# A change to a kernel

A Trainium2 kernel in raw Bass for eight cores. Each change is traced through the code before it is run; then its result is given, and at the end why.

## The inputs

From the reference program:

~~~python
kernel_name = 'mk_decoder_preln_d1_seqx_r4_006ba0'
~~~

The reference program's inputs, by name, type and shape, before any split over the cores:

~~~text
x: float32 [32, 128, 512]
ctx_512: float32 [32, 128, 128]
L0_attn_W_in: float32 [512, 1536]
L0_attn_b_in: float32 [1536]
L0_attn_W_out: float32 [512, 512]
L0_attn_b_out: float32 [512]
L0_attn_gamma: float32 [512]
L0_attn_beta: float32 [512]
L0_ffn_W_r: float32 [8, 512]
L0_ffn_b_r: float32 [8]
L0_ffn_W1: float32 [2048, 512]
L0_ffn_b1: float32 [2048]
L0_ffn_W2: float32 [512, 2048]
L0_ffn_b2: float32 [512]
L0_ffn_A1: float32 [8, 8, 512]
L0_ffn_B1: float32 [8, 2048, 8]
L0_ffn_A2: float32 [8, 8, 2048]
L0_ffn_B2: float32 [8, 512, 8]
~~~

## The kernel

This version passes the check below. Parts that the changes do not touch are left out, as marked.

~~~python
from contextlib import ExitStack
import numpy as np
import concourse.bass as bass
from concourse import mybir
F32 = mybir.dt.float32
F16 = mybir.dt.float16
ALU = mybir.AluOpType
ACT = mybir.ActivationFunctionType
AX = mybir.AxisListType
NCORES = 8
P = 128
BATCH, S, D = 32, 128, 512
ROWS = BATCH // NCORES
GB = 2
NG = ROWS // GB
T = GB * S
KC = D // P
# ... lines 18 to 43 left out
    def __init__(self, sem, per_group, by=1):
        self.sem, self.per_group, self.by = sem, per_group, by
    def count(self, g, k=None):
        k = self.per_group if k is None else k
        return g * (self.per_group * self.by) + k * self.by
class Chain:
    def __init__(self, eng, sig):
        self.eng, self.sig, self.g, self.n = eng, sig, 0, 0
    def begin(self, g):
        self.g, self.n = g, 0
# ... lines 54 to 61 left out
def build(nc, x_d, keys_d, ctx_d, kconst_d, w_in_d, cols_d, b_kv_d, w_out_d, b_out_d,
          a1r_d, b_r_d, w1t_d, w2t_d, b2_d, b1t_d, a2t_d, b2t_d, rope_d, kd_d, out_d):
    ctx = ExitStack()
    with ctx:
# ... lines 66 to 101 left out
        X = sb("X", [P, NG, GB, D])
        stat = sb("stat", [P, NG, GB, 6])
        mv = sb("mv", [P, NG, 3, GB, 2])
        nrm = sb("nrm", [P, NG, 11, GB])
# ... lines 106 to 120 left out
        ss = sb("ss", [P, NG, GB, 2])
        wn = sb("wn", [P, NG, GB])
        acol = sb("acol", [P, NG, GB, KC])
        bqa = sb("bqa", [P, NG, GB, KC])
# ... lines 125 to 161 left out
        both = sb("both", [P, GB])
# ... lines 163 to 211 left out
        x_in = [sem(f"x{g}_loaded") for g in range(NG)]
# ... lines 213 to 236 left out
        y_ps = sig("y_in_psum", GB)
        x1_rdy = sig("x1_ready", GB)
# ... lines 239 to 264 left out
        h3_lo = sig("h3T_low", GB)
        u1_ps = sig("u1_in_psum", GB)
        top_rdy = sig("top_logits_ready", 1)
        rho_rdy = sig("rho_ready", 2 * GB)
        zz_rdy = sig("z_parts_ready", 1)
        zT_ps = sig("zT_in_psum", 1)
        zT_rdy = sig("zT_ready", 1)
        drho_rdy = sig("rho_diagonal_ready", GB)
        rho_ps = sig("rho_rows_in_psum", 1)
        rhoB_rdy = sig("rho_rows_ready", 1)
        dve_s1 = sig("vector_step_stats1", GB)
        dve_l1 = sig("vector_step_l1", GB)
        dve_rot = sig("vector_step_rotation", 7 * GB)
        dve_s2 = sig("vector_step_stats2", GB)
        dve_x = sig("vector_step_x", 29 - GB)
        pool_n1 = sig("pool_step_norm1", NORM_STEPS)
        pool_l1 = sig("pool_step_l1", 2 * GB)
        pool_x = sig("pool_step_x", 2 * GB)
        f1_ps = sig("hidden1_in_psum", FC)
        h1_rdy = sig("hidden1_ready", FC)
        f2_ps = sig("hidden2_in_psum", FC)
        h2_rdy = sig("hidden2_ready", FC)
        t2_rdy = sig("weighted2_ready", FC)
        t2_hi = sig("weighted2_high", FC)
        t2_lo = sig("weighted2_low", FC)
        hs_rdy = sig("hidden_sum_ready", FC)
        hs_hi = sig("hidden_sum_high", FC)
        hs_lo = sig("hidden_sum_low", FC)
        s_a2f = sem("adapter_down_in_fp32_loaded")
        u2_used = sig("u2_product_done", FC)
        us_ps = sig("u2_and_us_in_psum", 1)
        z2_rdy = sig("z2_parts_ready", 1)
        z2T_ps = sig("z2T_in_psum", 1)
        z2T_rdy = sig("z2T_ready", 1)
        yf_ps = sig("ffn_out_in_psum", GB)
        b2_added = sig("b2_added", GB)
        out_rdy = sig("out_ready", GB)
        out_st = sig("out_stored", GB, 16)
        dve_ff = sig("vector_step_ffn", 9)
        w_in_v = w_in_d.rearrange("(k p) n -> p k n", p=P)
        w1_v = w1t_d.rearrange("(k p) n -> p k n", p=P)
        w2_v = w2t_d.rearrange("(c p) n -> p c n", p=P)
        pieces = []
        for k in range(KC):
            pieces.append(([((0, P), w_in_v[:, k, D:])], (2 * D,), w_in[:, 0, k, D:], w_in[:, 1, k, D:], SW))
        for k in range(KC):
            pieces.append(([((0, P), w_in_v[:, k, 0:D])], (D,), w_in[:, 0, k, 0:D], w_in[:, 1, k, 0:D], SW))
        pieces.append(([((0, P), w_out_d.rearrange("(k p) n -> p k n", p=P))], (KC, D), w_out[:, 0], w_out[:, 1], SW))
        pieces.append(([((0, ER), b1t_d), ((ER, P), b1t_d)], (F,), lb1h[:, :], lb1l[:, :], LORA_SCALE * SW))
        pieces.append(([((0, P), a1r_d.rearrange("(k p) n -> p k n", p=P))], (KC, U1W), a1r[:, :, 0, :], a1r[:, :, 1, :], SW))
        pieces.append(([((0, ER), b2t_d), ((ER, P), b2t_d)], (D,), lb2h[:, :], lb2l[:, :], LORA_SCALE * SW))
        pieces.append(([((0, P), a2t_d.rearrange("(c p) n -> p c n", p=P))], (FC, ER), a2[:, :, 0, :], a2[:, :, 1, :], SW))
        for k in range(KC):
            pieces.append(([((0, P), w1_v[:, k, :])], (F,), w1[:, 0, k, :], w1[:, 1, k, :], SW))
        for k in range(KC):
            pieces.append(([((0, P), w2_v[:, 4 * k:4 * k + 4, :])], (4, D), w2[:, 0, 4 * k:4 * k + 4, :], w2[:, 1, 4 * k:4 * k + 4, :], SW))
        n_pieces = len(pieces)
        W_OUT = 2 * KC
        BEFORE_W2 = n_pieces - KC
        POOL_PIECES = [W_OUT + 1, W_OUT + 5]
        slot_of = [0, 1, 2, 3, 5, 6, 7, 8, 4, 13, 9, 10, 11, 4, 12, 13, 12, 14, 15, 4, 14]
        def staged(i, rows=P):
            shape = pieces[i][1]
            place, first, _ = stages[slot_of[i]]
            v = places[place][0:rows, first:first + int(np.prod(shape))]
            return v.rearrange("p (a n) -> p a n", a=shape[0]) if len(shape) == 2 else v
        def stage_count(i):
            return 16 * sum(len(pieces[j][0]) for j in range(i + 1) if slot_of[j] == slot_of[i])
        def split_before(i):
            place, first, n = stages[slot_of[i]]
            return max((j + 1 for j in range(i) for q, f, m in [stages[slot_of[j]]]
                        if q == place and f < first + n and first < f + m), default=0)
        def wait_split(eng, n):
            by_pool = sum(i < n for i in POOL_PIECES)
            if n > by_pool:
                eng.wait_ge(s_lo, n - by_pool)
            if by_pool:
                eng.wait_ge(s_lo_p, by_pool)
        block = ctx.enter_context(nc.Block())
        @block.sync
# ... lines 345 to 351 stand in the diff
                    sp.dma_start(staged(i)[r0:r1], src).then_inc(s_stage[slot_of[i]], 16)
            def spread_keys(g):
                for a in range(2):
                    for i, part in enumerate((0, 0, 1)):
                        at = a * SLOT + i * DH
                        sp.dma_start(kx[at:at + DH, :, :, a, :],
                                     kd_d[part, g * GB:(g + 1) * GB].rearrange("b (g d) t -> d b g t", d=DH)).then_inc(kx_in.sem, 16)
            def store_max(g, b):
                sp.wait_ge(mT_rdy.sem, mT_rdy.count(g, b + 1))
                for a in range(2):
                    for i in range(2):
                        at = a * SLOT + 3 * DH + i
                        sp.dma_start(QxT[g][b][at:at + 1, :, :], mT[a * PAIRS:(a + 1) * PAIRS, b, i, :]).then_inc(mT_in[b].sem, 16)
            sp.dma_start(rope[:, :, :], rope_d).then_inc(s_rope, 16)
            sp.dma_start(X[:, 0, :, :], x_d[0:GB].rearrange('b s d -> s b d')).then_inc(x_in[0], 16)
            sp.dma_start(cols[:, :], cols_d).then_inc(s_cols, 16)
            load_piece(0)
            load_piece(1)
            load_piece(2)
            sp.wait_ge(s_const, N_CONST)
            sp.dma_start(bias_stage[0:2, :], b_kv_d.rearrange('(h n) -> h n', h=2)).then_inc(s_bias, 16)
            sp.dma_start(bias_stage[2:3, :], b_out_d.unsqueeze(0)).then_inc(s_bias, 16)
            sp.dma_start(bias_stage[32:34, :], b_kv_d.rearrange('(h n) -> h n', h=2)).then_inc(s_bias, 16)
            sp.dma_start(bias_stage[34:35, :], b_out_d.unsqueeze(0)).then_inc(s_bias, 16)
            sp.dma_start(bias_stage[64:66, :], b_kv_d.rearrange('(h n) -> h n', h=2)).then_inc(s_bias, 16)
            sp.dma_start(bias_stage[66:67, :], b_out_d.unsqueeze(0)).then_inc(s_bias, 16)
            sp.dma_start(bias_stage[96:98, :], b_kv_d.rearrange('(h n) -> h n', h=2)).then_inc(s_bias, 16)
            load_piece(3)
            sp.dma_start(X[:, 1, :, :], x_d[GB:2 * GB].rearrange('b s d -> s b d')).then_inc(x_in[1], 16)
            sp.dma_start(bias_stage[98:99, :], b_out_d.unsqueeze(0)).then_inc(s_bias, 16)
            load_piece(4)
            load_piece(5)
            load_piece(6)
            load_piece(7)
            load_piece(W_OUT)
            sp.dma_start(keys[:, :, :], keys_d.rearrange('b n t -> n b t')).then_inc(s_kc, 16)
            load_piece(W_OUT + 1)
            load_piece(10)
            load_piece(11)
            load_piece(12)
            sp.wait_ge(s_khi, 1)
            sp.wait_ge(s_klo, 1)
            sp.dma_start(kd_d.rearrange('a b n t -> n a b t'), khl[:, :, :, :]).then_inc(s_kd, 16)
            sp.dma_start(kx[48:64, :, :, 0, :], kconst_d).then_inc(s_kconst, 16)
            sp.dma_start(kx[112:128, :, :, 1, :], kconst_d).then_inc(s_kconst, 16)
            sp.wait_ge(s_kd, 16)
            spread_keys(0)
            load_piece(W_OUT + 5)
            load_piece(W_OUT + 6)
            load_piece(W_OUT + 7)
            sp.wait_ge(a_ps.sem, a_ps.count(0))
            sp.dma_start(vst, ctx_d[0:GB].rearrange('b t n -> t b n')).then_inc(v_in.sem, 16)
            sp.dma_start(b2b[:, :], b2_d.partition_broadcast(P)).then_inc(s_rows, 16)
            store_max(0, 0)
            store_max(0, 1)
            load_piece(W_OUT + 8)
            sp.wait_ge(pr_rdy.sem, pr_rdy.count(1, 1))
            sp.dma_start(a2f, a2t_d.rearrange('(c p) n -> p c n', p=P)).then_inc(s_a2f, 16)
            sp.dma_start(brb[:, :], b_r_d.partition_broadcast(P)).then_inc(s_rows, 16)
            sp.wait_ge(st_ps.sem, st_ps.count(0))
            spread_keys(1)
            load_piece(17)
            load_piece(18)
            load_piece(19)
            sp.wait_ge(pv_done.sem, pv_done.count(0))
            sp.dma_start(vst, ctx_d[GB:2 * GB].rearrange('b t n -> t b n')).then_inc(v_in.sem, 16)
            load_piece(20)
            store_max(1, 0)
            store_max(1, 1)
            sp.wait_ge(out_rdy.sem, out_rdy.count(0, 1))
            sp.dma_start(out_d[0], OUT[:, 0, :]).then_inc(out_st.sem, 16)
            sp.wait_ge(out_rdy.sem, out_rdy.count(0, 2))
            sp.dma_start(out_d[1], OUT[:, 1, :]).then_inc(out_st.sem, 16)
            sp.wait_ge(out_rdy.sem, out_rdy.count(1, 1))
            sp.dma_start(out_d[2], OUT[:, 0, :]).then_inc(out_st.sem, 16)
            sp.wait_ge(out_rdy.sem, out_rdy.count(1, 2))
            sp.dma_start(out_d[3], OUT[:, 1, :]).then_inc(out_st.sem, 16)
            sp.wait_ge(out_st.sem, out_st.count(NG - 1))
        @block.gpsimd
        def _(pool):
# ... lines 432 to 451 left out
            def low_weights(i, part=0, parts=1):
                low = pieces[i][3]
                rows, n = low.shape[0], pieces[i][1][0] // parts
                cs = slice(part * n, (part + 1) * n)
                pool.wait_ge(s_hi, i + 1)
                made = pool.tensor_tensor(low[:, cs], staged(i, rows)[:, cs], pieces[i][2][0:rows, cs], ALU.subtract)
                if part == parts - 1:
                    made.then_inc(s_lo_p, 1)
            def norm_scales(g):
                n1.begin(g)
# ... lines 462 to 494 left out
            l1.begin(0)
# ... lines 496 to 498 left out
            low_weights(W_OUT + 1, 0, 4)
            low_weights(W_OUT + 1, 1, 4)
            low_weights(W_OUT + 1, 2, 4)
            xc.begin(0)
            query_norm(0, 0)
            query_norm(0, 1)
            low_weights(W_OUT + 1, 3, 4)
            l1.begin(1)
# ... lines 507 to 509 left out
            low_weights(W_OUT + 5, 0, 4)
            low_weights(W_OUT + 5, 1, 4)
            low_weights(W_OUT + 5, 2, 4)
            low_weights(W_OUT + 5, 3, 4)
# ... lines 514 to 516 left out
            xc.begin(1)
# ... lines 518 to 539 left out
        def _(act):
# ... lines 541 to 543 left out
            def high_weights(i):
                if i in POOL_PIECES:
                    act.wait_ge(s_scaled, POOL_PIECES.index(i) + 1)
                else:
                    act.wait_ge(s_stage[slot_of[i]], stage_count(i))
                act.activation(pieces[i][2], staged(i), ACT.Copy, scale=1.0 if i in POOL_PIECES else pieces[i][4]).then_inc(s_hi, 1)
# ... lines 550 to 600 left out
            def exps(g, b, u):
# ... lines 602 to 609 left out
                elif n == 6:
                    wait_split(act, BEFORE_W2 + 3 if g else W_OUT + 6)
# ... lines 612 to 640 left out
            high_weights(0)
            high_weights(1)
# ... lines 643 to 645 left out
            high_weights(2)
            high_weights(3)
# ... lines 648 to 650 left out
            high_weights(4)
            high_xn(0, 1)
            high_weights(5)
            high_weights(6)
            keep_k(0, 0)
            make_base(0, 0)
            make_base(0, 1)
            kv_norm(0, 0, 0)
            kv_norm(0, 0, 1)
            high_weights(7)
            high_weights(W_OUT)
            high_keys()
            kv_norm(0, 1, 0)
            keep_k(0, 1)
            scale_xn(1, 0)
            scale_weights(W_OUT + 1)
            kv_norm(0, 1, 1)
            scale_xn(1, 1)
            wait_split(act, W_OUT)
            high_xn(1, 0)
            high_xn(1, 1)
            scale_q(0, 0, 0)
            scale_q(0, 0, 1)
            scale_q(0, 0, 2)
            scale_q(0, 0, 3)
            scale_q(0, 1, 0)
            scale_q(0, 1, 1)
            scale_q(0, 1, 2)
            scale_q(0, 1, 3)
            high_weights(W_OUT + 1)
            make_base(1, 0)
            high_weights(10)
            act.wait_ge(s_pconst, N_PCONST)
            act.wait_ge(s_const, N_CONST)
            high_query(0, 0)
            high_weights(11)
            high_weights(12)
            keep_k(1, 0)
            make_base(1, 1)
            kv_norm(1, 0, 0)
            kv_norm(1, 0, 1)
            high_query(0, 1)
            second_queries(0, 0)
            keep_k(1, 1)
            kv_norm(1, 1, 0)
            kv_norm(1, 1, 1)
            scale_weights(W_OUT + 5)
            high_weights(W_OUT + 5)
            second_queries(0, 1)
            high_weights(W_OUT + 6)
            high_weights(W_OUT + 7)
            scale_q(1, 0, 0)
            high_values(0, 0)
            scale_q(1, 0, 1)
            high_values(0, 1)
            scale_q(1, 0, 2)
            scale_q(1, 0, 3)
            exps(0, 0, 0)
            exps(0, 0, 1)
            exps(0, 0, 2)
            exps(0, 0, 3)
            exps(0, 0, 4)
            exps(0, 0, 5)
            exps(0, 0, 6)
            exps(0, 0, 7)
            scale_q(1, 1, 0)
            scale_q(1, 1, 1)
            scale_q(1, 1, 2)
            scale_q(1, 1, 3)
            copy_values(0, 0, 0)
            copy_values(0, 0, 1)
            exps(0, 1, 0)
            exps(0, 1, 1)
            exps(0, 1, 2)
            exps(0, 1, 3)
            exps(0, 1, 4)
            exps(0, 1, 5)
            exps(0, 1, 6)
            exps(0, 1, 7)
            copy_values(0, 1, 0)
            copy_values(0, 1, 1)
            high_weights(W_OUT + 8)
# ... lines 733 to 741 stand in the diff
            gelu(0, 1, H2, f2_ps, h2_rdy, t2_rdy)
            high_hidden(0, 0)
            gelu(0, 3, H1, f1_ps, h1_rdy, hs_rdy)
            gelu(0, 2, H2, f2_ps, h2_rdy, t2_rdy)
            high_hidden(0, 1)
            gelu(0, 4, H1, f1_ps, h1_rdy, hs_rdy)
            gelu(0, 3, H2, f2_ps, h2_rdy, t2_rdy)
            high_hidden(0, 2)
            gelu(0, 5, H1, f1_ps, h1_rdy, hs_rdy)
            gelu(0, 4, H2, f2_ps, h2_rdy, t2_rdy)
            high_hidden(0, 3)
            high_weights(18)
            gelu(0, 6, H1, f1_ps, h1_rdy, hs_rdy)
            gelu(0, 5, H2, f2_ps, h2_rdy, t2_rdy)
            high_hidden(0, 4)
            second_queries(1, 0)
            high_hidden(0, 5)
            gelu(0, 7, H1, f1_ps, h1_rdy, hs_rdy)
            gelu(0, 6, H2, f2_ps, h2_rdy, t2_rdy)
            gelu(0, 8, H1, f1_ps, h1_rdy, hs_rdy)
            gelu(0, 7, H2, f2_ps, h2_rdy, t2_rdy)
            high_query(1, 1)
            high_hidden(0, 6)
            gelu(0, 9, H1, f1_ps, h1_rdy, hs_rdy)
            gelu(0, 8, H2, f2_ps, h2_rdy, t2_rdy)
            gelu(0, 10, H1, f1_ps, h1_rdy, hs_rdy)
            gelu(0, 9, H2, f2_ps, h2_rdy, t2_rdy)
            high_hidden(0, 7)
            high_hidden(0, 8)
            high_values(1, 0)
            high_weights(19)
            high_values(1, 1)
            high_hidden(0, 9)
            gelu(0, 11, H1, f1_ps, h1_rdy, hs_rdy)
            gelu(0, 10, H2, f2_ps, h2_rdy, t2_rdy)
            gelu(0, 12, H1, f1_ps, h1_rdy, hs_rdy)
            gelu(0, 11, H2, f2_ps, h2_rdy, t2_rdy)
            second_queries(1, 1)
            high_hidden(0, 10)
            high_hidden(0, 11)
            gelu(0, 13, H1, f1_ps, h1_rdy, hs_rdy)
            gelu(0, 12, H2, f2_ps, h2_rdy, t2_rdy)
            gelu(0, 14, H1, f1_ps, h1_rdy, hs_rdy)
            gelu(0, 13, H2, f2_ps, h2_rdy, t2_rdy)
            high_hidden(0, 12)
            high_hidden(0, 13)
            gelu(0, 15, H1, f1_ps, h1_rdy, hs_rdy)
            gelu(0, 14, H2, f2_ps, h2_rdy, t2_rdy)
            gelu(0, 15, H2, f2_ps, h2_rdy, t2_rdy)
            high_weights(20)
            high_hidden(0, 14)
            high_hidden(0, 15)
            exps(1, 0, 0)
            exps(1, 0, 1)
            exps(1, 0, 2)
            exps(1, 0, 3)
            exps(1, 0, 4)
            exps(1, 0, 5)
            exps(1, 0, 6)
            exps(1, 0, 7)
            exps(1, 1, 0)
            copy_values(1, 0, 0)
            exps(1, 1, 1)
            exps(1, 1, 2)
            exps(1, 1, 3)
            copy_values(1, 0, 1)
            exps(1, 1, 4)
            exps(1, 1, 5)
            exps(1, 1, 6)
            exps(1, 1, 7)
            copy_values(1, 1, 0)
            copy_values(1, 1, 1)
            high_h3(1, 0)
            high_h3(1, 1)
            router_exps(1)
            act.wait_ge(out_st.sem, out_st.count(0))
            gelu(1, 0, H1, f1_ps, h1_rdy, hs_rdy)
            gelu(1, 1, H1, f1_ps, h1_rdy, hs_rdy)
            gelu(1, 0, H2, f2_ps, h2_rdy, t2_rdy)
            gelu(1, 2, H1, f1_ps, h1_rdy, hs_rdy)
# ... lines 822 to 883 left out
        def _(dve):
# ... lines 885 to 897 left out
            def low_weights(i, part=0, parts=1):
                loads, shape, hi, lo, scale = pieces[i]
                rows, n = lo.shape[0], shape[0] // parts
                cs = slice(part * n, (part + 1) * n)
                dve.wait_ge(s_hi, i + 1)
                low = dve.scalar_tensor_tensor(lo[:, cs], staged(i, rows)[:, cs], scale, hi[0:rows, cs], ALU.mult, ALU.subtract)
                if part == parts - 1:
                    low.then_inc(s_lo, 1)
# ... lines 906 to 967 left out
            def make_x1(g, b):
                dve.wait_ge(y_ps.sem, y_ps.count(g, b + 1))
                dve.wait_ge(base_rdy.sem, base_rdy.count(g, b + 1))
                dve.scalar_tensor_tensor(X[:, g, b, :], Y_B[g][b][:, :], 1.0 / (SQ * SW), X[:, g, b, :], ALU.mult, ALU.add).then_inc(x1_rdy.sem, 1)
            def stats_x1(g, b):
                dve.wait_ge(x1_rdy.sem, x1_rdy.count(g, b + 1))
                stats(st2, g, 1, b, stats2)
# ... lines 975 to 1012 left out
            def make_h3(g, b):
                dve.wait_ge(norm3.sem, norm3.count(g, b + 1))
                dve.tensor_scalar(XN[:, b, :], X[:, g, b, :], mv[:, g, 2, b, 0:1], nrm[:, g, 9, b:b + 1], ALU.subtract, ALU.mult).then_inc(h3_rdy.sem, 1)
            def low_h3(g, b):
                dve.wait_ge(h3_hi.sem, h3_hi.count(g, b + 1))
                bs = slice(b * S, (b + 1) * S)
                dve.scalar_tensor_tensor(h3T[:, 1, :, bs], AB[b][:, :].rearrange("p (k t) -> p k t", k=KC), SX, h3T[:, 0, :, bs], ALU.mult, ALU.subtract).then_inc(h3_lo.sem, 1)
# ... lines 1020 to 1059 left out
            def expert_weights(g):
                dve.wait_ge(rho_rdy.sem, rho_rdy.count(g))
                ff.begin(g)
# ... lines 1063 to 1113 left out
            st1, st2 = (Chain(dve, dve_s1), Chain(dve, dve_s2))
            st1.begin(0)
# ... lines 1116 to 1120 left out
            low_weights(0)
            low_weights(1)
            low_xn(0, 0)
            low_weights(2)
            low_weights(3)
            st1.begin(1)
# ... lines 1127 to 1129 left out
            low_weights(4)
            stats_x(1, 1)
            st1.end()
            low_weights(5)
            turned.begin(0)
# ... lines 1135 to 1137 left out
            low_weights(6)
# ... lines 1139 to 1142 left out
            low_weights(7)
            turn_v(0, 1)
            low_weights(W_OUT)
            turn_k(0, 1)
            multiply_rest(0, 1)
            add_turned(0, 1)
            turned.end()
            multiply_turned(0, 1)
            l1.begin(0)
            make_a(0, 0)
            low_xn(1, 0)
            low_xn(1, 1)
            make_a(0, 1)
            l1.end()
            high_qa(0, 0)
            low_qa(0, 0)
            low_keys()
            high_qa(0, 1)
            low_qa(0, 1)
            make_x1(0, 0)
            st2.begin(0)
            stats_x1(0, 0)
            dve.wait_ge(s_pconst, N_PCONST)
            make_query(0, 0)
            make_x1(0, 1)
            stats_x1(0, 1)
            st2.end()
            xc.begin(0)
            low_query(0, 0)
            low_weights(W_OUT + 2)
            low_weights(W_OUT + 3)
            low_weights(W_OUT + 4)
            turned.begin(1)
            turn_v(1, 0)
            turn_k(1, 0)
            make_query(0, 1)
            add_turned(1, 0)
            multiply_rest(1, 0)
            multiply_turned(1, 0)
            first_queries(0, 0)
            low_query(0, 1)
            take_max(0, 0, 0)
            take_max(0, 0, 1)
            turn_v(1, 1)
            turn_k(1, 1)
            take_max(0, 0, 2)
            take_max(0, 0, 3)
            add_turned(1, 1)
            turned.end()
            take_max(0, 0, 4)
            take_max(0, 0, 5)
            first_queries(0, 1)
            take_max(0, 0, 6)
            take_max(0, 0, 7)
            multiply_rest(1, 1)
            split_max(0, 0)
            take_max(0, 1, 0)
            take_max(0, 1, 1)
            l1.begin(1)
            make_a(1, 0)
            take_max(0, 1, 2)
            multiply_turned(1, 1)
            take_max(0, 1, 3)
            take_max(0, 1, 4)
            take_max(0, 1, 5)
            take_max(0, 1, 6)
            take_max(0, 1, 7)
            make_a(1, 1)
            l1.end()
            split_max(0, 1)
            low_weights(W_OUT + 6)
            high_qa(1, 0)
            low_weights(W_OUT + 7)
            low_qa(1, 0)
            divide_values(0, 0, 0)
            divide_values(0, 0, 1)
            high_qa(1, 1)
            add_attention(0, 0, 0)
            add_attention(0, 0, 1)
            stats_x2(0, 0)
            make_h3(0, 0)
            low_qa(1, 1)
            divide_values(0, 1, 0)
            add_attention(0, 1, 0)
# ... lines 1227 to 1247 stand in the diff
            make_query(1, 0)
            weigh_hidden(0, 0)
            sum_hidden(0, 0)
            stats_x1(1, 1)
            st2.end()
            weigh_hidden(0, 1)
            sum_hidden(0, 1)
            xc.begin(1)
            low_query(1, 0)
            low_sum(0, 0)
            weigh_hidden(0, 2)
            sum_hidden(0, 2)
            first_queries(1, 0)
            low_sum(0, 1)
            weigh_hidden(0, 3)
            sum_hidden(0, 3)
            take_max(1, 0, 0)
            low_sum(0, 2)
            weigh_hidden(0, 4)
            sum_hidden(0, 4)
            take_max(1, 0, 1)
            low_weights(17, 1, 2)
            low_sum(0, 3)
            weigh_hidden(0, 5)
            sum_hidden(0, 5)
            take_max(1, 0, 2)
            low_sum(0, 4)
            make_query(1, 1)
            weigh_hidden(0, 6)
            sum_hidden(0, 6)
            low_sum(0, 5)
            take_max(1, 0, 3)
            weigh_hidden(0, 7)
            take_max(1, 0, 4)
            sum_hidden(0, 7)
            weigh_hidden(0, 8)
            low_sum(0, 6)
            sum_hidden(0, 8)
            take_max(1, 0, 5)
            low_query(1, 1)
            low_sum(0, 7)
            low_sum(0, 8)
            weigh_hidden(0, 9)
            sum_hidden(0, 9)
            take_max(1, 0, 6)
            first_queries(1, 1)
            take_max(1, 0, 7)
            weigh_hidden(0, 10)
            sum_hidden(0, 10)
            low_sum(0, 9)
            take_max(1, 1, 0)
            weigh_hidden(0, 11)
            sum_hidden(0, 11)
            take_max(1, 1, 1)
            low_sum(0, 10)
            take_max(1, 1, 2)
            split_max(1, 0)
            weigh_hidden(0, 12)
            sum_hidden(0, 12)
            take_max(1, 1, 3)
            weigh_hidden(0, 13)
            low_sum(0, 11)
            sum_hidden(0, 13)
            low_sum(0, 12)
            low_sum(0, 13)
            weigh_hidden(0, 14)
            sum_hidden(0, 14)
            weigh_hidden(0, 15)
            sum_hidden(0, 15)
            low_weights(18, 0, 2)
            low_weights(18, 1, 2)
            take_max(1, 1, 4)
            take_max(1, 1, 5)
            take_max(1, 1, 6)
            take_max(1, 1, 7)
            low_sum(0, 14)
            split_max(1, 1)
            low_sum(0, 15)
            low_weights(19, 0, 2)
            low_weights(19, 1, 2)
            low_weights(20, 0, 2)
            low_weights(20, 1, 2)
# ... lines 1330 to 1338 left out
            make_h3(1, 0)
# ... lines 1340 to 1344 left out
            low_h3(1, 0)
            make_h3(1, 1)
            read_router(1, 0)
            output(0, 0, FB[0])
            low_h3(1, 1)
# ... lines 1350 to 1415 left out
        def _(pe):
# ... lines 1417 to 1461 left out
            def project_q(g, c):
                if c % 2 == 0:
                    if g == 0:
                        wait_split(pe, W_OUT)
# ... lines 1466 to 1484 left out
            def project_y(g, b, chunks):
                if chunks[0] == 0:
                    pe.wait_ge(qa_lo.sem, qa_lo.count(g, b + 1))
                    if g == 0:
                        wait_split(pe, W_OUT + 1)
# ... lines 1490 to 1498 left out
                if chunks[-1] == KC - 1:
                    pe.wait_ge(s_bias_lo, 2)
                    mm(Y_B[g][b][:, :], unit16[0:SLOT, 2, :], bias_rows[0:SLOT, :], start=False, stop=True, skip_group_check=True).then_inc(y_ps.sem, 1)
# ... lines 1502 to 1521 left out
            def scores_for_max(g, b, u):
                n = KVH * b + u
                bank = AB[3 + u % 2]
                if u == 0:
                    pe.wait_ge(qxT_a.sem, qxT_a.count(g, b + 1))
                    pe.wait_ge(kx_in.sem, kx_in.count(g))
                    pe.wait_ge(s_kconst, 32)
                    if (g, b) == (0, 0):
                        pe.wait_ge(x1_rdy.sem, x1_rdy.count(0))
                    if (g, b) == (1, 0):
                        pe.wait_ge(h2_rdy.sem, h2_rdy.count(0, 3))
                if u == 4:
                    pe.wait_ge(qxT_b.sem, qxT_b.count(g, b + 1))
                if n >= 2:
                    pe.wait_ge(max_done.sem, max_done.count(g, n - 1))
                for q in range(2):
                    last = mm(bank[:, q * 2 * P:(q + 1) * 2 * P], QxT[g][b][:, 2 * u + q, :],
                              kx[:, b, u, :, :].rearrange("p h t -> p (h t)"), start=True, stop=True)
                last.then_inc(sc_ps.sem, 1)
            def shifted_scores(g, b, u):
                n = KVH * b + u
                if u == 0:
                    pe.wait_ge(mT_in[b].sem, mT_in[b].count(g))
                    pe.wait_ge(qxT_a.sem, qxT_a.count(g))
                    pe.wait_ge(qxT_b.sem, qxT_b.count(g))
                if n >= 2:
                    pe.wait_ge(ex_rdy.sem, ex_rdy.count(g, n - 1))
                for a in range(2):
                    last = mm(AB[1 + u % 2][:, a * 2 * P:(a + 1) * 2 * P], kx[:, b, u, a, :],
                              QxT[g][b][:, 2 * u:2 * u + 2, :].rearrange("p q t -> p (q t)"), start=True, stop=True)
                last.then_inc(st_ps.sem, 1)
            def weigh_values(g, b, h):
                if h == 0:
                    pe.wait_ge(v_rdy.sem, v_rdy.count(g, b + 1))
                    pe.wait_ge(mT_rdy.sem, mT_rdy.count(g))
                if b:
                    pe.wait_ge(ot_rdy.sem, ot_rdy.count(g, h + 1))
                n = KVH * b + HPG * h
                pe.wait_ge(ex_rdy.sem, ex_rdy.count(g, n + HPG))
                for i in range(HPG):
                    last = mm(AB[3 + h][i * 2 * DH:(i + 1) * 2 * DH, :], vf[:, b, HPG * h + i, :], ex[(n + i) % RING], start=True, stop=True, skip_group_check=True)
                last.then_inc(pv_done.sem, 1)
            def turn_values(g, b, h):
                pe.wait_ge(ot_rdy.sem, ot_rdy.count(g, 2 * b + h + 1))
                if h:
                    pe.wait_ge(on_rdy.sem, on_rdy.count(g, 2 * b + 1))
                elif g == 0:
                    if b:
                        pe.wait_ge(a_rdy.sem, a_rdy.count(1))
                    else:
                        pe.wait_ge(kv_used.sem, kv_used.count(1))
                elif b:
                    pe.wait_ge(z2T_rdy.sem, z2T_rdy.count(0))
                else:
                    pe.wait_ge(h2_rdy.sem, h2_rdy.count(0))
                for a in range(2):
                    for q in range(2):
                        at, src = (2 * q + a) * P, (2 * a + q) * P
                        last = pe.transpose(O_B[b][:, at:at + P], OT[h][:, src:src + P], idf[:, :])
                last.then_inc(o_ps.sem, 1)
            def adapter_and_router(g, b):
                pe.wait_ge(h3_lo.sem, h3_lo.count(g, b + 1))
                at = b * 2 * U1W
                bs = slice(b * S, (b + 1) * S)
                for k in range(KC):
                    mm(AB[0][:, at:at + 2 * U1W], h3T[:, 0, k, bs], a1r[:, k, :, :].rearrange("p h w -> p (h w)"),
                       start=(k == 0), stop=False, skip_group_check=True)
                    last = mm(AB[0][:, at:at + U1W], h3T[:, 1, k, bs], a1r[:, k, 0, :], start=False, stop=(k == KC - 1), skip_group_check=True)
                last.then_inc(u1_ps.sem, 1)
            def turn_routing(g):
                pe.wait_ge(zz_rdy.sem, zz_rdy.count(g))
                for k in range(2):
                    for b in range(GB):
                        dst = AB[0][:, 0:T].bitcast(F16)[:, (k * GB + b) * S:(k * GB + b + 1) * S]
                        last = pe.transpose(dst, zz[:, b, k].rearrange("p h e -> p (h e)"), idb[:, :])
                last.then_inc(zT_ps.sem, 1)
                pe.wait_ge(drho_rdy.sem, drho_rdy.count(g))
                for b in range(GB):
                    last = mm(AB[1][:, b * S:(b + 1) * S], ones[:, :], drho[:, b, :], start=True, stop=True)
                last.then_inc(rho_ps.sem, 1)
            def hidden(g, c):
                if c == 0:
# ... lines 1604 to 1610 stand in the diff
                    pe.wait_ge(out_rdy.sem, out_rdy.count(g - 1, 1 if c == 0 else 2))
                cs = slice(c * P, (c + 1) * P)
                for k in range(KC):
                    for xp, wp in PASSES:
                        mm(HB[g][c][:, 0:T], w1[:, wp, k, cs], h3T[:, xp, k, :], start=(k == 0 and (xp, wp) == PASSES[0]), stop=False,
                           skip_group_check=True)
            def adapter_in(g, c, k):
                cs = slice(c * P, (c + 1) * P)
                mm(HB[g][c][:, 0:T], lb1h[:, cs], zT[:, k, :], start=False, stop=False, skip_group_check=True)
                return mm(HB[g][c][:, 0:T], lb1l[:, cs], zT[:, k, :], start=False, stop=True, skip_group_check=True)
            def first_hidden(g, c):
                if c == 0:
                    pe.wait_ge(zT_rdy.sem, zT_rdy.count(g))
                    pe.wait_ge(rhoB_rdy.sem, rhoB_rdy.count(g))
                adapter_in(g, c, 0).then_inc(f1_ps.sem, 1)
            def second_hidden(g, c):
                pe.wait_ge(h1_rdy.sem, h1_rdy.count(g, c + 1))
                adapter_in(g, c, 1).then_inc(f2_ps.sem, 1)
            def down(c, at, hi, lo, first):
                mm(UB[:, at:at + 2 * ER], hi, a2[:, c, :, :].rearrange("p h e -> p (h e)"), start=first, stop=False, skip_group_check=True)
                return mm(UB[:, at:at + ER], lo, a2[:, c, 0, :], start=False, stop=(c == FC - 1), skip_group_check=True)
            def second_down(g, c):
                if g:
                    pe.wait_ge(t2_lo.sem, t2_lo.count(0, c + 1))
                    pe.wait_ge(t2_hi.sem, t2_hi.count(0, c + 1))
                else:
                    pe.wait_ge(t2_rdy.sem, t2_rdy.count(g, c + 1))
                    if c == 0:
                        pe.wait_ge(s_a2f, 16)
                for b in range(GB):
                    bs = slice(b * S, (b + 1) * S)
                    if g:
                        last = down(c, b * 2 * ER, t2s[:, c % 2, 0, bs], t2s[:, c % 2, 1, bs], c == 0 and b == 0)
                    else:
                        last = mm(UB[:, b * 2 * ER:b * 2 * ER + ER], T2[:, c % 2, bs], a2f[:, c, :], start=(c == 0 and b == 0), stop=(c == FC - 1), skip_group_check=True)
                last.then_inc(u2_used.sem, 1)
            def sum_down(g, c):
                pe.wait_ge(hs_lo.sem, hs_lo.count(g, c + 1))
                pe.wait_ge(hs_hi.sem, hs_hi.count(g, c + 1))
                for b in range(GB):
                    bs = slice(b * S, (b + 1) * S)
                    last = down(c, (2 + b) * 2 * ER, hs[:, 0, c, bs], hs[:, 1, c, bs], False)
                if c == FC - 1:
                    last.then_inc(us_ps.sem, 1)
            def width_chunk(b, bank, c):
                for xp, wp in PASSES:
                    mm(bank[:, :], hs[:, xp, c, b * S:(b + 1) * S], w2[:, wp, c, :], start=(c == 0 and (xp, wp) == PASSES[0]), stop=False,
                       skip_group_check=True)
            def width_out(g, b, c):
                if b == 0 and c % KC == 0:
                    wait_split(pe, BEFORE_W2 + c // KC + 1)
                if c == 0:
                    pe.wait_ge(h2_rdy.sem, h2_rdy.count(g, FC - 1 + b))
                if b == 0:
                    pe.wait_ge(hs_hi.sem, hs_hi.count(g, c + 1))
                    pe.wait_ge(hs_lo.sem, hs_lo.count(g, c + 1))
                width_chunk(b, FB[b], c)
            def width_out_last(g, c):
                pe.wait_ge(hs_hi.sem, hs_hi.count(g, c + 1))
                pe.wait_ge(hs_lo.sem, hs_lo.count(g, c + 1))
                for b in range(GB):
                    width_chunk(b, YL[b], c)
            def turn_z2(g):
                pe.wait_ge(z2_rdy.sem, z2_rdy.count(g))
                for b in range(GB):
                    dst = UB[:, 0:GB * S // 2].bitcast(F16)[:, b * S:(b + 1) * S]
                    last = pe.transpose(dst, z2s[:, b].rearrange("p h e -> p (h e)"), idb[:, :])
                last.then_inc(z2T_ps.sem, 1)
            def adapter_up(g, b, bank):
                pe.wait_ge(z2T_rdy.sem, z2T_rdy.count(g))
                mm(bank[:, :], z2T[:, b, :], lb2h[:, :], start=False, stop=False, skip_group_check=True)
                mm(bank[:, :], z2T[:, b, :], lb2l[:, :], start=False, stop=True, skip_group_check=True).then_inc(yf_ps.sem, 1)
            pe.wait_ge(s_pconst, N_PCONST)
            keep_warm(AB[0], WARM_UP[0])
            pe.wait_ge(s_const, N_CONST)
            turn_xn(0, 0)
            turn_xn(0, 1)
            keep_warm(AB[0], WARM_UP[1])
            project_kv(0, 0, 0)
            project_kv(0, 0, 1)
# ... lines 1691 to 1763 left out
            wait_split(pe, W_OUT + 3)
# ... lines 1765 to 2085 left out
~~~

## The check

Each version is built for the chip and then run in the instruction-level simulator with its race detector on. The run must end, and the outputs must be finite and agree with the reference within bounds. A version can fail by a data race, a semaphore race, a deadlock, NaN or inf, wrong values, a read of memory that it has not written, or a refusal by the build. The simulator fills memory that was never written with NaN and refuses most reads of bytes that still belong to an earlier tile.

## Change 1, to the kernel above

~~~diff
--- before.py
+++ after.py
@@ -345,7 +345,7 @@
         def _(sp):
             def load_piece(i):
                 if i >= BEFORE_W2:
-                    sp.wait_ge(x1_rdy.sem, x1_rdy.count(NG - 1))
+                    sp.wait_ge(y_ps.sem, y_ps.count(NG - 1))
                 if split_before(i):
                     wait_split(sp, split_before(i))
                 for (r0, r1), src in pieces[i][0]:
@@ -733,9 +733,9 @@
             high_h3(0, 0)
             high_h3(0, 1)
             router_exps(0)
+            high_weights(17)
             gelu(0, 0, H1, f1_ps, h1_rdy, hs_rdy)
             gelu(0, 1, H1, f1_ps, h1_rdy, hs_rdy)
-            high_weights(17)
             gelu(0, 0, H2, f2_ps, h2_rdy, t2_rdy)
             high_query(1, 0)
             gelu(0, 2, H1, f1_ps, h1_rdy, hs_rdy)
@@ -1227,21 +1227,21 @@
             divide_values(0, 1, 1)
             add_attention(0, 1, 1)
             stats_x2(0, 1)
-            low_weights(W_OUT + 8)
-            make_h3(0, 1)
             low_h3(0, 0)
             make_x1(1, 0)
-            make_x1(1, 1)
+            make_h3(0, 1)
+            low_weights(W_OUT + 8)
+            low_h3(0, 1)
             dve.wait_ge(s_rows, 16 * N_ROWS)
             read_router(0, 0)
-            low_h3(0, 1)
-            st2.begin(1)
-            stats_x1(1, 0)
             read_router(0, 1)
             rank(0)
             route(0)
             xc.end()
             keep_routing(0)
+            make_x1(1, 1)
+            st2.begin(1)
+            stats_x1(1, 0)
             expert_weights(0)
             keep_ratio(0)
             low_weights(17, 0, 2)
@@ -1604,7 +1604,9 @@
                     pe.wait_ge(h3_lo.sem, h3_lo.count(g))
                     if g == 0:
                         wait_split(pe, BEFORE_W2)
-                        pe.wait_ge(x1_rdy.sem, x1_rdy.count(1))
+                        pe.wait_ge(x1_rdy.sem, x1_rdy.count(1, 1))
+                if g == 0 and c == 3:
+                    pe.wait_ge(x1_rdy.sem, x1_rdy.count(1))
                 if c >= 5:
                     pe.wait_ge(h2_rdy.sem, h2_rdy.count(g, {5: 1, 6: 4}.get(c, c - 2)))
                 elif g and c in (0, 3):
~~~

### Trace

1. The diff, hunk by hunk.
 - sync `load_piece`, i >= 17: the wait goes from `x1_rdy` to `y_ps`, both at count 4.
 - scalar: `high_weights(17)` moves ahead of `gelu(0, 0, H1...)` and `gelu(0, 1, H1...)`.
 - vector: `low_weights(16)`, `make_h3(0, 1)`, `low_h3(0, 1)`, `make_x1(1, 1)` and the start of `st2` group 1 move. Among what they touch are h3T, AB[1], X, `s_lo`, `h3_lo` and `x1_rdy`.
 - tensor `hidden(0, c)`: c = 0 waits for `x1_rdy` 3 instead of 4, and c = 3 waits for 4.

2. Sync. `count(1)` is 1*2 + 2 = 4 for either signal. `y_ps` 4 says that PE has finished both Y accumulations of group 1; `x1_rdy` 4 added the vector reads of them and `base_rdy`. Could the lost base edge matter? Sync has already passed `st_ps.count(0)`, whose scores wait for `ex_rdy`. Those exps stand after `make_base(1, 1)` on the scalar queue, so base work is ordered. The `stages` table is left out, so other users of the staging bytes cannot be checked.

3. Scalar. Could piece 17 now block the queue for ever? Its load needs `y_ps` 4 and older splits, and no longer needs `make_x1(1, 1)`. `router_exps(0)` still precedes it, so routing is not held. The printed lines show no cycle.

4. Split counts. Pieces 9 and 13 belong to Pool, so vector increments `s_lo` for 0–8, 10, 11, 12, 14, 15, 16. `low_weights(16)` remains after 15 and before 17. The count keeps its meaning.

5. `hidden`. c = 0 passes at `x1_rdy` 3, after `make_x1(1, 0)`; c = 1 and 2 need nothing more; c = 3 needs 4. `make_x1(1, 1)` now follows `keep_routing(0)`. Is the bank of `Y_B[1][1]` untouched by chunks 0, 1 and 2? The HB and Y_B tables are left out. The `(0, 3)` waits for group 1 suggest chunk 3 opens a separate bank, but that does not prove the Y_B mapping. This stays open.

6. Router banks. `adapter_and_router(g, b)` begins with `pe.wait_ge(h3_lo.sem, h3_lo.count(g, b + 1))` and writes `AB[0][:, at:at + 2 * U1W]` with `at = b * 2 * U1W`. Both batches therefore write bank AB[0], in different columns. Its only printed wait is `h3_lo`: 1 for (0, 0), 2 for (0, 1).

7. Before the change, vector ran `low_h3(0, 0)`, later `read_router(0, 0)`, then `low_h3(0, 1)`. The second adapter needs `h3_lo` 2, which came only behind the first router read. After it, the order is `low_h3(0, 0)`, `make_x1(1, 0)`, `make_h3(0, 1)`, `low_weights(16)`, `low_h3(0, 1)`, `read_router(0, 0)`. `h3_lo` 2 is now raised before the read of batch 0.

8. Does `read_router(0, 0)` perhaps wait for both adapters? Its body is left out, but the unchanged group 1 order decides it: `read_router(1, 0)` stands before `low_h3(1, 1)`. A wait there for `u1_ps` of both batches would need adapter (1, 1), which needs `h3_lo` 4, which comes later on the same vector queue. The passing kernel would hang. Group 0 had the same order. So the read can wait for the first adapter at most.

9. Run it: `h3_lo` 1 releases adapter (0, 0), which writes AB[0] and raises `u1_ps` to 1. Vector then raises `h3_lo` to 2. PE may start adapter (0, 1) into AB[0] while vector reads the router logits of batch 0 from AB[0]. The columns differ, yet the Trainium skill's PSUM page says that a TensorE write and a VectorE access on the same bank and quadrant collide even at disjoint columns. Both use all 128 partitions here. No printed wait orders the read against the second write. The PE call order is left out, but a guard there would have been redundant before, since `h3_lo` 2 supplied it.

10. Remaining: does the early `low_h3(0, 1)` itself conflict? It reads AB[1], while adapter (0, 0) writes AB[0]. `make_h3(0, 1)` writes XN[:, 1] and still waits for `norm3`. `stats_x1(1, 0)` still follows `make_x1(1, 0)`. These orders hold on the printed lines.

11. Weighing: step 9 is an unordered pair on PSUM bank AB[0], exposed by swapping `low_h3(0, 1)` ahead of `read_router(0, 0)`. Step 5's mapping is a weaker possibility of the same class. No deadlock or value fault appears ahead of it. The forecast is a race report for the bank AB[0].

Verdict before the run: it fails with a data race (chance of passing: 10 in 100).

### Result

The version failed with a data race.

~~~text
PsumBankConflict: PSUM bank conflict (core 0): PE WRITE(bank3) and the earlier DVE READ(bank3) both use PSUM bank 3, partitions 0-31, and nothing orders them: the earlier instruction is DVE instruction #169 and engine PE is only synchronized with DVE instructions through #168.
Prior Instruction I-1318 : DVE TensorReduce wait:S[u1_in_psum]>=1 out=[dt.float32@rt_set:[[144, 128], [1, 72]]] in=[dt.float32@bank3_set:[[512, 128], [1, 72], [72, 2]]] op=AluOpType.add axis=AxisListType.X  update:S[vector_step_x]++1
Current Instruction I-2597 :  PE Matmult wait:S[h3T_low]>=2 out=[dt.float32@bank3_set+144:[[512, 128], [1, 144]]] in=[dt.float16@a1r_set:[[576, 128], [1, 144]], dt.float16@xnT0_then_h3T_set+128:[[2048, 128], [1, 128]]] start_tensor_calc=True stop_tensor_calc=False tile_size=(128, 128) tile_position=(0, 0) 
~~~

## Trying a fix

Step 9 found this fault: PE's `h3T_low` >= 2 write with at = 144 is adapter (0, 1), and the DVE TensorReduce waiting for `u1_in_psum` >= 1 is the read of batch 0. DVE #169 lies just past the ordered #168. `low_h3(0, 1)` must follow `read_router(0, 0)`, as in group 1.

~~~diff
--- before.py
+++ after.py
@@ -1232,7 +1232,7 @@
             make_h3(0, 1)
             low_weights(W_OUT + 8)
-            low_h3(0, 1)
             dve.wait_ge(s_rows, 16 * N_ROWS)
             read_router(0, 0)
+            low_h3(0, 1)
             read_router(0, 1)
             rank(0)
~~~

With the patch `h3_lo` 2 again comes behind the read of AB[0], so the second adapter cannot reach the bank early; no count changes. The read needs only the first adapter, so no new wait cycle appears. What remains is what the race may have hidden: the unprinted mapping of `Y_B[1][1]` against hidden chunks 0 to 2, the `y_ps` wait before staging loads, and a cycle through `keep_routing(0)` and chunk 3. A pass is more likely than not. Chance of passing: 73 in 100.

The patched version passed the check.

The run confirms that `low_h3(0, 1)` behind `read_router(0, 0)` closes the reported conflict and that no other fault shows; the patched version was not run on a chip. The patch cures the fault. It gives up one reordering of the change, the early second low half, and with it the overlap of adapter (0, 1) with batch 0's router read. The other hunks passed only together, so none is proven alone.

## Why change 1 failed

The deciding rule is on the Trainium skill's PSUM page: two engines on one bank and quadrant at once collide, even in disjoint columns. Before the change, `low_h3(0, 1)` stood behind `read_router(0, 0)` on the vector's FIFO queue, so the wait for `h3_lo` 2 covered the read as well. A chip would be harmed if the accesses overlapped: the page gives `PSUM_COLLISION`, status 1004 and mostly wrong read data.

The trace in hindsight. The forecast was right, and steps 7 and 9 decided it. Step 8 inferred the wait of `read_router`, whose body is left out, from group 1's order; the message confirms it with `S[u1_in_psum]>=1`. Step 9 rested on the left-out PE call order, and the message shows that no guard stood there. Step 5's doubt about `Y_B[1][1]` and chunks 0 to 2, and step 2's about the `stages` table, are settled for the check: the patched version keeps the new `hidden` waits and the `y_ps` wait, and it passed.

To carry over. When a call that raises a semaphore moves ahead of a PSUM access on the same queue, check whether another engine's next access to that bank and quadrant had only that semaphore's count to hold it behind the first access, even if the columns differ.
